# Two-layer routed expert feed-forward over two images with gating and mixing

A Trainium2 kernel in raw Bass, and a series of changes to it. Each change is traced through the code, then its result is given.

The kernel runs four units, two layers of two images, and each unit passes its routed token pairs through 36 tiles of 256 slots. Units 0 and 1 form one run of tiles 0 to 71, and units 2 and 3 form a second run of tiles 72 to 143. For each tile the gpsimd engine gathers rows, the tensor engine does `turn_x`, `up`, `down` and `turn_y`, the scalar engine copies or activates each result out of PSUM, and the gpsimd engine scatters the rows. Routing, mixing and stores are inserted between and within tile steps at the times listed in `WHEN`, and those that need `turn_ps` take its two banks in turn. Counting semaphores order everything, with each tile's waits computed from its number in the whole sequence.

## The inputs

The reference program's inputs, by name, type and shape:

~~~text
x: float32 [2, 128, 64, 64]
L0_conv_w1: float32 [128, 1, 64, 1]
L0_conv_w2: float32 [128, 1, 1, 64]
L0_conv_g1: float32 [128]
L0_conv_b1: float32 [128]
L0_conv_g2: float32 [128]
L0_conv_b2: float32 [128]
L0_conv_lw1: float32 [256, 128]
L0_conv_lb1: float32 [256]
L0_conv_lw2: float32 [128, 256]
L0_conv_lb2: float32 [128]
L0_ffn_Wr: float32 [8, 128]
L0_ffn_br: float32 [8]
L0_ffn_W1: float32 [8, 128, 512]
L0_ffn_b1: float32 [8, 512]
L0_ffn_W2: float32 [8, 512, 128]
L0_ffn_b2: float32 [8, 128]
L1_conv_w1: float32 [8, 128]
L1_conv_b1: float32 [8]
L1_conv_w2: float32 [128, 8]
L1_conv_b2: float32 [128]
L1_ffn_gate_w: float32 [128, 8]
L1_ffn_gate_b: float32 [8]
L1_ffn_w1: float32 [8, 128, 512]
L1_ffn_b1: float32 [8, 512]
L1_ffn_w2: float32 [8, 512, 128]
L1_ffn_b2: float32 [8, 128]
~~~

## The kernel

This version passes the check below. Parts that the changes do not touch are left out, as marked.

~~~python
from contextlib import ExitStack
import numpy as np
import concourse.bass as bass
from concourse import mybir
ALU = mybir.AluOpType
ACT = mybir.ActivationFunctionType
AX = mybir.AxisListType
F32 = mybir.dt.float32
BF16 = mybir.dt.bfloat16
I32 = mybir.dt.int32
U32 = mybir.dt.uint32
P = 128
IMAGES, SIDE = 2, 64
TOKENS = SIDE * SIDE
BLOCKS = TOKENS // P
GROUP = 4
GROUPS = BLOCKS // GROUP
EXPERTS, CHOICES, HIDDEN = 8, 2, 512
CHUNKS = HIDDEN // P
PAIRS = CHOICES * TOKENS
SLOTS = 256
HALVES = SLOTS // P
FULL = -((EXPERTS * P - PAIRS) // SLOTS)
SPLIT = -((2 * FULL - (PAIRS - EXPERTS) // P - EXPERTS) // HALVES)
TILES = FULL + SPLIT
LOADS = FULL + SPLIT * HALVES
EMPTY = 2 * PAIRS
RING = 4
W_RING = 6
QUARTERS = 4
KERNELS = 7
BANDS = 3
SHARED = SIDE * 3 // 4
UNITS = 4
HALF = BLOCKS // 2
BIAS = 2 * HIDDEN
EXPERT = BIAS + CHUNKS + 1
FIRST = 7 * P + 6
LATER = 3 * EXPERTS + 1
ROWS = 4 * P + 1
W_AHEAD = 4
G_AHEAD = 4
RUNS = [(0, 1), (2, 3)]
BY_SCALAR = [(3, 7), (1, 4, 7)]
BY_VECTOR = sum(GROUPS - len(groups) for groups in BY_SCALAR)
AFTER_UP, AFTER_DOWN = 0.3, 0.6
def mixing(b, read, state, norm, route, slots, rows, invert):
    u = 2 + b
    steps = [(read, "outputs", b, 0, 1, 2, 3)]
    steps += [(state[q], "mix_state", b, q) for q in range(QUARTERS)]
    steps += [(norm, "mix_norm", b, *range(QUARTERS)), (norm, "mix_score", b), (norm + AFTER_UP, "mix_score_out", b)]
    for half in range(2):
        steps += [(route[half], "route_turn", u, half), (route[half], "route_products", u, half)]
    steps += [(slots, "route_slots", u), (slots, "route_exp", u)]
    steps += [(rows[q], "route_rows", u, q) for q in range(QUARTERS)]
    steps += [(invert[i], "route_invert", u, *divmod(i, 2)) for i in range(2 * CHOICES)]
    return steps + [(rows[-1], "route_store", u)]
WHEN = [
    [(4, "route_turn", 1, 0), (6, "route_turn", 1, 1), (8, "route_products", 1, 0), (10, "route_products", 1, 1),
     (13, "route_exp", 1), (13.3, "route_slots", 1), (20, "route_invert", 1, 0, 0), (21, "route_invert", 1, 0, 1),
     (23, "route_invert", 1, 1, 0), (24, "route_invert", 1, 1, 1), (26, "route_store", 1)],
    mixing(0, read=3, state=(6, 7, 7.6, 8), norm=11, route=(28.6, 29.3), slots=32, rows=(31, 32.6, 33, 34),
           invert=(35.6, 36.6, 37, 38)),
    mixing(1, read=0, state=(2, 2.6, 3, 4), norm=5, route=(23.6, 24.3), slots=26.6, rows=(26, 27, 27.6, 28),
           invert=(29, 30, 30.6, 31)),
    [(8, "outputs", 2, 0), (10, "outputs", 2, 1), (12, "outputs", 2, 2), (14, "outputs", 2, 3),
     (24, "last_store", 0), (TILES + 2, "outputs", 3, *range(GROUPS)), (TILES + 2, "last_store", 1)],
]
class Count:
    def __init__(self, sem, eng):
        self.sem, self.eng, self.n = sem, eng, 0
    def step(self, ins=None):
        self.n += 1
        if ins is not None:
            ins.then_inc(self.sem, 1)
    def wait(self, back=0):
        self.eng.wait_ge(self.sem, self.n - back)
class Tile:
    def __init__(self, unit, j):
        self.s = unit * TILES + j
        run = next(r for r in RUNS if unit in r)
        self.first, self.last = run[0] * TILES, (run[-1] + 1) * TILES - 1
    def at(self, d=0):
        return divmod(self.s + d, TILES)
    def has(self, d=0):
        return self.first <= self.s + d <= self.last
    def old(self, d):
        return self.s + d >= 0
    def done(self, d=0, per=1, part=None):
        return (self.s + d) * per + (per if part is None else part)
    def slot(self, n, d=0):
        return (self.s + d) % n
    def landed(self, d=0, each=1):
        return ((self.s + d) // RING + 1) * 16 * each
    def parts(self, d=0):
        return HALVES if self.at(d)[1] >= FULL else 1
    def load(self, h=0, d=0):
        unit, at = self.at(d)
        return unit * LOADS + (at if at < FULL else FULL + HALVES * (at - FULL) + h)
def columns(t, d=0):
    n = t.parts(d)
    return [(h, slice(h * SLOTS // n, (h + 1) * SLOTS // n)) for h in range(n)]
def tile_of_load(n):
    unit, i = divmod(n, LOADS)
    return unit * TILES + (i if i < FULL else FULL + (i - FULL) // HALVES)
def tile_steps(unit, step, between):
    extra = 2 * ends_run(unit)
    def insert(at):
        if round(at, 1) in between:
            between[round(at, 1)]()
    for j in range(TILES + extra):
        insert(j)
        step(Tile(unit, j), lambda part, j=j: insert(j + part))
    if extra:
        insert(TILES + extra)
def begins_run(u):
    return any(u == r[0] for r in RUNS)
def ends_run(u):
    return any(u == r[-1] for r in RUNS)
def plan(u, **work):
    found = {}
    for at, name, *args in WHEN[u]:
        if name in work:
            at = round(at, 1)
            before = found.get(at)
            found[at] = (lambda before=before, f=work[name], args=args: (before and before(), f(*args)))
    return found
def build(nc, x, x_tokens, experts, first, later, rows, out):
    with ExitStack() as ctx:
        def sb(name, shape, dt=F32):
            return ctx.enter_context(nc.sbuf_tensor(name, shape, dt))
        def ps(name, shape, dt=F32):
            return ctx.enter_context(nc.psum_tensor(name, shape, dt))
        def sem(name):
            return ctx.enter_context(nc.semaphore(name))
        xn_rows = [nc.dram_tensor(f"xn_rows{u}", [TOKENS, P], F32).ap() for u in range(UNITS)]
        y_rows = [nc.dram_tensor(f"y_rows{u}", [PAIRS, P], F32).ap() for u in range(UNITS)]
# ... lines 138 to 224 left out
        def one_hots(u, k):
            lanes = shared if k == 0 else hT if u == 0 else work[1]
            blocks = hot_blocks if k == 0 else work[2]
            if lanes is hT:
                lanes = hT[:].rearrange("p a c s -> p (a c s)")
            return (lanes[:, 0:P * BLOCKS // 2].bitcast(BF16).rearrange("p (g q t) -> p g q t", g=GROUPS, t=GROUP),
                    blocks[:, 0:TILES * HALVES * BLOCKS].bitcast(BF16)
                    .rearrange("p (g a q t) -> p g a q t", a=2, g=GROUPS, t=GROUP))
        xT_ps = ps("xT_ps", [P, 512])
        h_ps = [ps(f"h_ps{i}", [P, 2, SLOTS]) for i in range(2)]
        yT_ps = ps("yT_ps", [P, 512])
        yr_ps = ps("yr_ps", [P, 4, P])
        turn_ps = ps("turn_ps", [P, 2, 512])
        acc_ps = ps("acc_ps", [P, 512])
        s_par = sem("params_loaded")
        s_first = sem("gate_parameters_loaded")
        s_x = [sem(f"image{b}_loaded") for b in range(IMAGES)]
        s_x_tok = [[sem(f"image{b}_tokens{q}_loaded") for q in range(QUARTERS)] for b in range(IMAGES)]
        s_const = sem("constants_made")
        s_own = sem("vector_steps")
# ... lines 245 to 249 left out
        s_ln_act = sem("group_normalised_by_scalar")
        s_ln = sem("normalised_group_for_tensor")
        s_state = sem("state_for_tensor")
        s_exp_in = sem("exp_input_ready")
        s_exp = sem("exp_done")
        s_stats = sem("token_statistics_ready")
        s_mul = sem("product_with_line_weights_made")
        s_sum = sem("product_with_line_weights_summed")
        s_xn = sem("normalised_rows_ready")
        s_xn_st = [sem(f"normalised_rows_stored{u}") for u in range(UNITS)]
        s_experts = sem("tile_experts_ready")
        s_rows = sem("tile_rows_ready")
        s_hot = sem("one_hots_ready")
        s_hot_used = sem("one_hots_used")
        s_gath = [sem(f"gathered{i}") for i in range(RING)]
        s_w = [sem(f"weights_loaded{i}") for i in range(W_RING)]
        s_xt_ps = sem("x_turned")
# ... lines 267 to 279 left out
        PARAMETERS = 2
        IDENT, CONSTS = 2, 18
        BANKS = (1 + 2 * GROUPS + 3) + UNITS * (GROUPS + 2) + IMAGES * (2 * GROUPS + 2)
        def quarter(q):
            return slice(q * BLOCKS // QUARTERS, (q + 1) * BLOCKS // QUARTERS)
        def pieces(u):
            return GROUPS if u == UNITS - 1 else QUARTERS
        def piece(u, q):
            return slice(q * BLOCKS // pieces(u), (q + 1) * BLOCKS // pieces(u))
        def combined(u):
            return BY_VECTOR + 2 * IMAGES * GROUPS + (u - IMAGES) * GROUPS
        def groups_of(*quarters):
            return [g for q in quarters for g in range(q * GROUPS // QUARTERS, (q + 1) * GROUPS // QUARTERS)]
        def banks_read(eng, n):
            for i in range(2):
                eng.wait_ge(s_freed[i], (n + 1 - i) // 2 + 1)
        block = ctx.enter_context(nc.Block())
        @block.sync
        def _(sp):
            loads = [0]
            def load_weights(upto):
                while loads[0] < upto:
# ... lines 302 to 306 left out
                    if n >= W_RING:
                        sp.wait_ge(s_y_sb, tile_of_load(n - W_RING) + 1)
                    e = sp.value_load(tile_expert[b][0:1, bass.ds(i, 1)], min_val=0, max_val=EXPERTS - 1)
                    w = n % W_RING
# ... lines 311 to 313 left out
            def store_normalised(u):
                for q in range(QUARTERS):
                    sp.wait_ge(s_xn, u * QUARTERS + q + 1)
                    sp.dma_start(xn_rows[u].rearrange("(p t) c -> p t c", t=BLOCKS)[:, quarter(q), :],
                                 work_tok[0][:, quarter(q), :]).then_inc(s_xn_st[u], 16)
            def load_outputs(u, *quarters):
                if quarters[0] == 0:
                    last = Tile(u, TILES - 1)
                    for d in range(RING):
                        sp.wait_ge(s_scat[last.slot(RING, -d)], last.landed(-d, HALVES))
                    sp.wait_ge(s_buf, u + 1)
                for q in quarters:
# ... lines 326 to 329 left out
            def store_image(b):
                u = UNITS - IMAGES + b
                for q in range(pieces(u)):
                    sp.wait_ge(s_ln, combined(u) + (q + 1) * GROUPS // pieces(u))
                    sp.dma_start(out[b][:, piece(u, q), :], tok[b][:, piece(u, q), :]).then_inc(s_done, 16)
            def weights(u):
                end = LOADS * (next(r[-1] for r in RUNS if u in r) + 1)
                def step(t, mid):
                    if t.has():
                        load_weights(min(end, t.load(t.parts() - 1) + 1 + W_AHEAD))
                tile_steps(u, step, plan(u, route_store=store_normalised, outputs=load_outputs, last_store=store_image))
            sp.dma_start(par[:], later).then_inc(s_par, 16)
            sp.dma_start(par_e[:], rows).then_inc(s_par, 16)
            for b in range(IMAGES):
                for q in range(QUARTERS):
                    sp.dma_start(tok[b][:, quarter(q), :], x_tokens[b][:, quarter(q), :]).then_inc(s_x_tok[b][q], 16)
            sp.dma_start(shared[:, 0:FIRST], first).then_inc(s_first, 16)
            for b in range(IMAGES):
                sp.dma_start(state[b][:], x[b].rearrange("c h w -> c (h w)")).then_inc(s_x[b], 16)
            store_normalised(0)
            for u in range(UNITS):
                weights(u)
            sp.wait_ge(s_done, 16 * sum(pieces(u) for u in range(UNITS - IMAGES, UNITS)))
        @block.gpsimd
        def _(pool):
            big = dict(allow_small_or_imprecise_dtypes=True)
            pool.memset(ident[:], 0.0).then_inc(s_const, 1)
            pool.wait_ge(s_const, 1)
            pool.affine_select(out=ident[:], in_=ident[:], compare_op=ALU.not_equal, fill=1.0, base=0,
                               pattern=[[-1, P]], channel_multiplier=1).then_inc(s_const, 1)
            pool.memset(ones[:], 1.0).then_inc(s_const, 1)
            pool.memset(half_no[:], 1.0).then_inc(s_const, 1)
            pool.memset(resets[:], 1.0).then_inc(s_const, 1)
            pool.wait_ge(s_const, IDENT + 3)
            pool.affine_select(out=before[:], in_=ones[:], compare_op=ALU.is_ge, fill=0.0, base=-1,
                               pattern=[[1, P]], channel_multiplier=-1).then_inc(s_const, 1)
            for b in range(IMAGES):
                pool.affine_select(out=half_no[:, b:b + 1], in_=half_no[:, b:b + 1], compare_op=ALU.is_ge, fill=0.0,
                                   base=(P // 2 - 1, -P // 2)[b], pattern=[[0, 1]], channel_multiplier=2 * b - 1) \
                    .then_inc(s_const, 1)
            pool.memset(resets[:, :, 0:1], 0.0).then_inc(s_const, 1)
            pool.iota(lane[:], [[1, P], [0, GROUP]], base=0, channel_multiplier=0, **big).then_inc(s_const, 1)
            pool.iota(block_no[:], [[1, TILES * HALVES], [0, GROUP]], base=0, channel_multiplier=0, **big).then_inc(s_const, 1)
            pool.iota(seat_no[:, 0:FULL], [[HALVES, FULL]], base=0, channel_multiplier=0, **big).then_inc(s_const, 1)
            pool.iota(seat_no[:, FULL:LOADS], [[1, LOADS - FULL]], base=HALVES * FULL, channel_multiplier=0, **big) \
                .then_inc(s_const, 1)
            pool.memset(unit_step[:], 1.0).then_inc(s_const, 1)
            pool.iota(row_hi[:], [[TOKENS, CHOICES]], base=0, channel_multiplier=BLOCKS, **big).then_inc(s_const, 1)
            pool.iota(row_lo[:], [[1, BLOCKS]], base=1, channel_multiplier=0, **big).then_inc(s_const, 1)
            pool.iota(rank_no[:], [[-1, EXPERTS]], base=EXPERTS, channel_multiplier=0, **big).then_inc(s_const, 1)
            pool.iota(step_no[:], [[1, KERNELS]], base=0, channel_multiplier=0, **big).then_inc(s_const, 1)
            def gather(t, d):
                s = t.slot(RING, d)
                unit, at = t.at(d)
                if t.old(d - RING):
                    pool.wait_ge(s_xt_ps, t.done(d - RING))
                for h in range(HALVES):
                    pool.indirect_dma_start(xg[:, s, h, :], None, xn_rows[unit],
                                            bass.IndirectOffsetOnAxis(ap=tile_rows[unit % 2][:, at, 0, h:h + 1], axis=0)) \
                        .then_inc(s_gath[s], 16)
            def scatter(t, d):
                s = t.slot(RING, d)
                unit, at = t.at(d)
                pool.wait_ge(s_yr_sb, t.done(d))
                for h in range(HALVES):
                    pool.indirect_dma_start(y_rows[unit],
                                            bass.IndirectOffsetOnAxis(ap=tile_rows[unit % 2][:, at, 1, h:h + 1], axis=0),
                                            yr[:, s, h, :], None, bounds_check=PAIRS - 1, oob_is_err=False) \
                        .then_inc(s_scat[s], 16)
            for u in range(UNITS):
                if begins_run(u):
                    pool.wait_ge(s_rows, u + 1)
                    pool.wait_ge(s_xn_st[u], 16 * QUARTERS)
                    for d in range(G_AHEAD):
                        gather(Tile(u, 0), d)
                def step(t, mid):
                    if t.has(G_AHEAD):
                        if t.at(G_AHEAD) == (u + 1, 0):
                            pool.wait_ge(s_rows, u + 2)
                            pool.wait_ge(s_xn_st[u + 1], 16 * QUARTERS)
                        gather(t, G_AHEAD)
                    if t.has(-2):
                        scatter(t, -2)
                tile_steps(u, step, plan(u))
        @block.scalar
        def _(act):
            turned = Count(s_turned, act)
            def next_bank():
                s = turned.n % 2
                turned.step()
                turned.wait()
                return s, turn_ps[:, s, :]
            def to_tokens(b, *parts):
                for g in [g for part in parts for g in range(part * GROUPS // 2, (part + 1) * GROUPS // 2)]:
                    s, bank = next_bank()
                    act.activation(tok[b][:, g * GROUP:(g + 1) * GROUP, :], bank.rearrange("p (t c) -> p t c", t=GROUP),
                                   ACT.Copy).then_inc(s_freed[s], 1)
            def copy_group(dst, g, sums=None):
                s, bank = next_bank()
                more = {} if sums is None else dict(accum_out=sums[:, g:g + 1])
                act.activation(dst[:, g * 512:(g + 1) * 512], bank, ACT.Copy, **more).then_inc(s_freed[s], 1)
            def to_channels(dst, *parts, sums=None):
                for g in groups_of(*parts):
                    copy_group(dst, g, sums)
            def copy_x(t, d):
                act.wait_ge(s_xt_ps, t.done(d))
                if t.old(d - 2):
                    act.wait_ge(s_h_ps, t.done(d - 2, 2))
                act.activation(xT[:, t.slot(2, d), :], xT_ps[:, 0:SLOTS], ACT.Copy).then_inc(s_xt_sb, 1)
            def activate(t):
                s = t.slot(2)
                unit, at = t.at()
                if t.old(-2):
                    act.wait_ge(s_y_ps, t.done(-2))
                func = ACT.Gelu if unit // IMAGES else ACT.Gelu_apprx_tanh
                for c in range(CHUNKS):
                    if c % 2 == 0:
                        act.wait_ge(s_h_ps, t.done(0, 2, c // 2 + 1))
                    for h, cols in columns(t):
                        ins = act.activation(hT[:, s, c, cols], h_ps[c // 2][:, c % 2, cols], func,
                                             bias=expert[:, t.load(h) % W_RING, BIAS + c:BIAS + c + 1])
                    if c % 2:
                        ins.then_inc(s_h_sb, 1)
            def copy_y(t, d):
                s = t.slot(2, d)
                act.wait_ge(s_y_ps, t.done(d))
                if t.old(d - 2):
                    act.wait_ge(s_yr_ps, t.done(d - 2))
                for h, cols in columns(t, d):
                    ins = act.activation(yT[:, s, cols], yT_ps[:, cols], ACT.Identity,
                                         bias=expert[:, t.load(h, d) % W_RING, EXPERT - 1:EXPERT])
                ins.then_inc(s_y_sb, 1)
            def copy_rows(t, d):
                s = t.slot(RING, d)
                if t.old(d - RING):
                    act.wait_ge(s_scat[s], t.landed(d - RING, HALVES))
                act.wait_ge(s_yr_ps, t.done(d))
                act.activation(yr[:, s, :, :], yr_ps[:, 0:HALVES, :], ACT.Copy).then_inc(s_yr_sb, 1)
            def route_exp(u):
                act.wait_ge(s_exp_in, 2 + u)
                act.activation(prob[:], za[:], ACT.Exp).then_inc(s_exp, 1)
                turned.n += 2
            def route_turn(u, *parts):
                to_tokens(u % IMAGES, *parts)
            def route_rows(u, *parts):
                if parts[0] == 0:
                    if u:
                        act.wait_ge(s_xn_st[u - 1], 16 * QUARTERS)
                    act.wait_ge(s_stats, u + 2)
                for part in parts:
                    for t in range(BLOCKS)[quarter(part)]:
# ... lines 481 to 483 left out
            def mix_state(b, *parts):
                to_channels(state[b], *parts)
            def mix_norm(b, *parts):
                to_channels(work[1], *parts, sums=gap_parts)
            def mix_score(b):
                turned.n += 2
            def last_products():
                u = UNITS - 1
                for q in range(pieces(u)):
                    act.wait_ge(s_y_in[u][q], 16 * CHOICES)
                    for t in range(BLOCKS)[piece(u, q)]:
                        ins = act.activation(work_tok[CHOICES][:, t, :], work_tok[CHOICES][:, t, :], ACT.Copy,
                                             scale=share[u % IMAGES][:, CHOICES - 1, t:t + 1])
                    ins.then_inc(s_shared, 1)
            def tiles(u):
                if begins_run(u):
                    copy_x(Tile(u, 0), 0)
                def step(t, mid):
                    if t.has(1):
                        copy_x(t, 1)
                    if t.has(0):
                        activate(t)
                    mid(AFTER_UP)
                    if t.has(-1):
                        copy_y(t, -1)
                    mid(AFTER_DOWN)
                    if t.has(-2):
                        copy_rows(t, -2)
                tile_steps(u, step, plan(u, route_turn=route_turn, route_exp=route_exp, mix_state=mix_state, mix_norm=mix_norm,
                                              route_rows=route_rows, mix_score=mix_score))
            turned.n += 1
            act.wait_ge(s_stats, 1)
            for b in range(IMAGES):
                for g in BY_SCALAR[b]:
                    for t in range(g * GROUP, (g + 1) * GROUP):
# ... lines 519 to 524 left out
            turned.n += 2
            act.wait_ge(s_exp_in, 1)
            act.activation(soft[:, 0, :], turn_ps[0:IMAGES, (turned.n - 1) % 2, 0:P], ACT.Exp, bias=soft_s[:, 1:2],
                           accum_out=soft_s[:, 2:3]).then_inc(s_exp, 1)
# ... lines 529 to 537 left out
        def _(pe):
            used = [0]
            def use():
                n = used[0]
                used[0] += 1
                pe.wait_ge(s_freed[n % 2], n // 2 + 1)
                return turn_ps[:, n % 2, :]
            def turn_blocks(source, group, to_tokens=True):
                bank = use()
                for k in range(GROUP):
                    t = group * GROUP + k
                    mm = pe.transpose(bank[:, k * P:(k + 1) * P], source(t), ident[:])
                mm.then_inc(s_turned, 1)
            def channel(b):
                return lambda t: state[b][:, t * P:(t + 1) * P]
            def route_turn(u, *parts):
                for part in parts:
                    pe.wait_ge(s_state, 2 * u + 1 + part)
                    for g in range(part * GROUPS // 2, (part + 1) * GROUPS // 2):
                        turn_blocks(channel(u % IMAGES), g)
            def route_products(u, *parts):
# ... lines 559 to 564 left out
                if parts[-1] == 1:
                    mm.then_inc(s_acc, 1)
            def route_slots(u):
                wait_ready()
                for lhs in (before, ones):
                    bank = use()
                    pe.matmul(bank[:, 0:EXPERTS * BLOCKS], lhs[:], chosen_any[:].rearrange("p e t -> p (e t)"),
                              start=True, stop=True).then_inc(s_turned, 1)
            def route_invert(u, k, half):
# ... lines 574 to 577 left out
                for t in range(half * HALF, (half + 1) * HALF):
                    mm = pe.matmul(acc_ps[:, 0:2 * n], hot_lane[:, t // GROUP, :, t % GROUP],
                                   hot_block[:, t // GROUP, :, :, t % GROUP]
                                   .rearrange("p a q -> p (a q)"), start=(k == 0 and t == 0),
                                   stop=(k == CHOICES - 1 and t == BLOCKS - 1))
                mm.then_inc(s_hot_used, 1)
            ready = [0]
            def wait_ready():
                ready[0] += 1
                pe.wait_ge(s_ready, ready[0])
            def turn_x(t, d):
                pe.wait_ge(s_gath[t.slot(RING, d)], t.landed(d, HALVES))
                if t.old(d - 1):
                    pe.wait_ge(s_xt_sb, t.done(d - 1))
                for h in range(HALVES):
                    mm = pe.transpose(xT_ps[:, h * P:(h + 1) * P], xg[:, t.slot(RING, d), h, :], ident[:])
                mm.then_inc(s_xt_ps, 1)
            def up(t):
                pe.wait_ge(s_xt_sb, t.done())
                for h in range(t.parts()):
                    pe.wait_ge(s_w[t.load(h) % W_RING], (t.load(h) // W_RING + 1) * 16)
                for c in range(CHUNKS):
                    if c % 2 == 0 and t.old(-1):
                        pe.wait_ge(s_h_sb, t.done(-1, 2, c // 2 + 1))
                    for h, cols in columns(t):
                        mm = pe.matmul(h_ps[c // 2][:, c % 2, cols], expert[:, t.load(h) % W_RING, c * P:(c + 1) * P],
                                       xT[:, t.slot(2), cols], start=True, stop=True)
                    if c % 2:
                        mm.then_inc(s_h_ps, 1)
            def down(t, d):
                s = t.slot(2, d)
                if t.old(d - 1):
                    pe.wait_ge(s_y_sb, t.done(d - 1))
                for h, cols in columns(t, d):
                    for c in range(CHUNKS):
                        if c % 2 == 0 and h == 0:
                            pe.wait_ge(s_h_sb, t.done(d, 2, c // 2 + 1))
                        mm = pe.matmul(yT_ps[:, cols], expert[:, t.load(h, d) % W_RING, HIDDEN + c * P:HIDDEN + (c + 1) * P],
                                       hT[:, s, c, cols], start=(c == 0), stop=(c == CHUNKS - 1))
                mm.then_inc(s_y_ps, 1)
            def turn_y(t, d):
                s = t.slot(2, d)
                pe.wait_ge(s_y_sb, t.done(d))
                if t.old(d - 1):
                    pe.wait_ge(s_yr_sb, t.done(d - 1))
                for h in range(HALVES):
                    mm = pe.transpose(yr_ps[:, h, :], yT[:, s, h * P:(h + 1) * P], ident[:])
                mm.then_inc(s_yr_ps, 1)
            def mix_state(b, *parts):
                turn_back(lambda t: tok[b][:, t, :], groups_of(*parts))
            def mix_norm(b, *parts):
                turn_back(lambda t: work_tok[0][:, t, :], groups_of(*parts))
            def mix_score(b):
                wait_ready()
                bank = use()
                pe.matmul(bank[0:EXPERTS, 0:1], mix_w1T, gap[:], start=True, stop=True).then_inc(s_turned, 1)
            def mix_score_out(b):
                wait_ready()
                bank = use()
                pe.matmul(bank[:, 0:1], mix_w2T, mix_h[:], start=True, stop=True).then_inc(s_turned, 1)
            def tiles(u):
                if begins_run(u):
                    turn_x(Tile(u, 0), 0)
                def step(t, mid):
                    if t.has(1):
                        turn_x(t, 1)
                    if t.has(0):
                        up(t)
                    mid(AFTER_UP)
                    if t.has(-1):
                        down(t, -1)
                    mid(AFTER_DOWN)
                    if t.has(-2):
                        turn_y(t, -2)
                tile_steps(u, step, plan(u, route_turn=route_turn, route_products=route_products,
                                             route_slots=route_slots,
                                             route_invert=route_invert, mix_state=mix_state, mix_norm=mix_norm, mix_score=mix_score,
                                             mix_score_out=mix_score_out))
            ln = [0]
            def turn_back(source, groups=range(GROUPS)):
                for g in groups:
                    ln[0] += 1
                    pe.wait_ge(s_ln, ln[0])
                    turn_blocks(source, g)
# ... lines 662 to 664 left out
            for layer in range(2):
                mm = pe.transpose(bank[:, layer * EXPERTS:(layer + 1) * EXPERTS], router[:, layer, :],
                                  ident[0:EXPERTS, 0:EXPERTS])
            mm.then_inc(s_turned, 1)
            by_scalar = [0]
            def turn_first(b):
                for g in range(GROUPS):
                    if g in BY_SCALAR[b]:
                        by_scalar[0] += 1
                        pe.wait_ge(s_ln_act, by_scalar[0])
                    else:
                        ln[0] += 1
                        pe.wait_ge(s_ln, ln[0])
                    turn_blocks(lambda t: tok[b][:, t, :], g)
            turn_first(0)
            turn_first(1)
            chunk = TOKENS // GROUPS
            def add_slabs(bank, slab):
                for g in range(GROUPS):
                    mm = pe.matmul(bank, ident[:], slab(g), start=(g == 0), stop=(g == GROUPS - 1))
                mm.then_inc(s_sum, 1)
            pe.wait_ge(s_mul, 1)
            add_slabs(h_ps[0][:].rearrange("p a s -> p (a s)"), lambda g: tok_flat[0][:, g * chunk:(g + 1) * chunk])
            pe.wait_ge(s_mul, 2)
            add_slabs(yT_ps[:].rearrange("p (h w) -> p h w", h=SIDE),
                      lambda g: by_row[0][:, :, g * SIDE // GROUPS:(g + 1) * SIDE // GROUPS])
            pe.wait_ge(s_mul, 3)
            add_slabs(h_ps[1][:].rearrange("p a s -> p (a s)"), lambda g: tok_flat[1][:, g * chunk:(g + 1) * chunk])
            pe.wait_ge(s_const, CONSTS)
            pe.wait_ge(s_first, 16)
            wait_ready()
            bank = use()
            for j in range(2):
                for k in range(IMAGES):
                    mm = pe.matmul(bank[:, j * IMAGES:(j + 1) * IMAGES], lw1[:, k, j * P:(j + 1) * P], dots_in[:, k, :],
                                   start=(k == 0), stop=(k == IMAGES - 1))
            mm.then_inc(s_turned, 1)
            wait_ready()
            bank = use()
            pe.matmul(bank[0:IMAGES, 0:P], unit_step[0:1, 0:IMAGES], gate_b2, start=True, stop=False)
            for j in range(2):
                mm = pe.matmul(bank[0:IMAGES, 0:P], hid[:, j, :], lw2T[:, j, :], start=False, stop=(j == 1))
            mm.then_inc(s_turned, 1)
            wait_ready()
            bank = use()
            pe.transpose(bank[:, 0:IMAGES], soft[:, 1, :], ident[0:IMAGES, 0:IMAGES]).then_inc(s_turned, 1)
            route_turn(0, 0, 1)
            route_products(0, 0, 1)
# ... lines 713 to 719 left out
        def _(dve):
# ... lines 721 to 723 left out
            def op(ins):
                own.step(ins)
                own.wait()
            def read():
                bank = turned.n % 2
                turned.step()
                turned.wait()
                return turn_ps[:, bank, :]
            def rsqrt(v, y, tmp):
                op(dve.tensor_scalar(tmp.bitcast(I32), v.bitcast(I32), 1, None, ALU.logical_shift_right))
                op(dve.tensor_scalar(y.bitcast(I32), tmp.bitcast(I32), -1.0, float(0x5F3759DF), ALU.mult, ALU.add))
                for _ in range(3):
                    op(dve.tensor_tensor(tmp, y, y, ALU.mult))
                    op(dve.scalar_tensor_tensor(tmp, tmp, -0.5, v, ALU.mult, ALU.mult))
                    op(dve.scalar_tensor_tensor(y, tmp, 1.5, y, ALU.add, ALU.mult))
            def moments(st, n, m, v, tmp, eps):
                op(dve.tensor_tensor(tmp, st[:, :, 1], st[:, :, 4], ALU.subtract))
                op(dve.tensor_tensor(m, st[:, :, 1], st[:, :, 4], ALU.add))
                op(dve.tensor_scalar(m, m, 0.5, None, ALU.mult))
                op(dve.scalar_tensor_tensor(tmp, tmp, 0.25, tmp, ALU.mult, ALU.mult))
                op(dve.tensor_tensor(v, st[:, :, 2], st[:, :, 5], ALU.add))
                op(dve.scalar_tensor_tensor(v, v, 1.0 / (2 * n), tmp, ALU.mult, ALU.add))
                op(dve.tensor_scalar(v, v, eps, None, ALU.add))
            def token_stats(eps, to=rstd):
                moments(stats[:], P // 2, mean[:], var[:], tmp_s[:], eps)
                rsqrt(var[:], to[:], tmp_s[:])
            def set_shift(to=shift, scale=rstd):
                op(dve.scalar_tensor_tensor(to[:], mean[:], -1.0, scale[:], ALU.mult, ALU.mult))
                dve.sem_inc(s_stats, 1)
            def to_tokens(b):
                for g in range(GROUPS):
                    s = turned.n % 2
                    turned.step()
                    dve.wait_ge(s_freed[s], (turned.n - 1) // 2 + 2)
                    for t in range(g * GROUP, (g + 1) * GROUP):
                        ins = dve.bn_stats(stats[:, t, :], tok[b][:, t, :])
                op(ins)
            def to_channels(groups=GROUPS):
                turned.n += groups
                banks_read(dve, turned.n)
            def normalise(src, dst):
                for g in range(GROUPS):
                    for t in range(g * GROUP, (g + 1) * GROUP):
                        ins = dve.tensor_scalar(dst[:, t, :], src[:, t, :], mean[:, t:t + 1], rstd[:, t:t + 1],
                                                ALU.subtract, ALU.mult)
                    groups.step(ins)
            def bc(ap, shape):
                return ap.to_broadcast(shape)
# ... lines 772 to 803 left out
            for b in range(IMAGES):
                turned.n += GROUPS
                banks_read(dve, turned.n)
                img, by_h = (m.rearrange("p (h w) -> p h w", h=SIDE) for m in (work[b][:], tok_flat[b]))
                dve.tensor_tensor(by_h, img, bc(conv_w[:, 0, :].unsqueeze(2), [P, SIDE, SIDE]), ALU.mult).then_inc(s_mul, 1)
                ins = dve.tensor_tensor(by_row[b], img, bc(conv_w[:, 1, :].unsqueeze(1), [P, SIDE, SIDE]), ALU.mult)
                if b == 0:
                    ins.then_inc(s_mul, 1)
                else:
                    op(ins)
            op(dve.tensor_reduce(lines[:, 1, 1, :], by_row[1], AX.X, ALU.add))
            summed = ((lines[:, 0, 0, :], h_ps[0][:].rearrange("p a (h w) -> p w (a h)", w=SIDE)),
                      (lines[:, 1, 0, :], yT_ps[:].rearrange("p (h w) -> p h w", h=SIDE)),
                      (lines[:, 0, 1, :], h_ps[1][:].rearrange("p a (h w) -> p w (a h)", w=SIDE)))
            for n, (line, slab) in enumerate(summed):
                dve.wait_ge(s_sum, n + 1)
                op(dve.tensor_reduce(line, slab, AX.X, ALU.add))
            for k in range(2):
                op(dve.bn_stats(stats[:, k, :], lines[:, k, :, :].rearrange("p b s -> p (b s)")))
            moments(stats[:, 0:2, :], SIDE, mean[:, 0:2], var[:, 0:2], tmp_s[:, 0:2], 1e-5)
            rsqrt(var[:, 0:2], rstd[:, 0:2], tmp_s[:, 0:2])
# ... lines 825 to 853 left out
            def halves():
                for q in range(2):
                    yield slice(q * TOKENS // 2, (q + 1) * TOKENS // 2)
            def add_gated(b):
                dve.wait_ge(s_x[b], 16)
                for half in halves():
                    dve.scalar_tensor_tensor(state[b][:, half], work[b][:, half], gate[:, b:b + 1],
                                             state[b][:, half], ALU.mult, ALU.add).then_inc(s_state, 1)
            def one_hot(k):
                op(dve.tensor_reduce(top[:, 1, :], zb[:], AX.X, ALU.max))
                op(dve.tensor_tensor(chosen[:, k, :, :].rearrange("p e t -> p t e"), zb[:],
                                     bc(top[:, 1, :].unsqueeze(2), [P, BLOCKS, EXPERTS]), ALU.is_equal))
            def route(u):
                layer, b = divmod(u, IMAGES)
                hot = u % 2
# ... lines 869 to 871 left out
                if u:
                    dve.wait_ge(s_xn, u * QUARTERS)
                token_stats(1e-5)
                set_shift()
# ... lines 876 to 946 left out
                        def by_group(row):
                            return row.rearrange("p (g t) -> p g t", t=GROUP)[:, gs, :].unsqueeze(2)
# ... lines 949 to 984 left out
                if u == 1:
                    dve.wait_ge(s_xn_st[0], 16 * QUARTERS)
                    for q in range(QUARTERS):
                        for t in range(BLOCKS)[quarter(q)]:
# ... lines 989 to 1009 left out
            def mix(b):
                for t in range(BLOCKS):
                    ins = dve.bn_stats(stats[:, t, :], tok[b][:, t, :])
                op(ins)
                dve.wait_ge(s_xn_st[1 + b], 16 * QUARTERS)
                token_stats(1e-6)
                normalise(tok[b], work_tok[0])
# ... lines 1017 to 1023 left out
                def bands(low, high, n=BANDS):
                    edges = [low + i * (high - low) // n for i in range(n + 1)]
                    return [slice(a, b) for a, b in zip(edges, edges[1:])]
                def grow_across(low=0, high=SIDE, n=BANDS):
                    for r in bands(low, high, n):
                        dve.tensor_tensor(across[:, r, 1:last], pool_in[:, r, 0:edge], pool_in[:, r, 2:SIDE], ALU.max)
                    op(dve.tensor_copy(across[:, low:high, 0:SIDE:last], pool_in[:, low:high, 1:last:edge - 1]))
                def grow_down(low=0, high=SIDE, n=BANDS):
                    for r in bands(max(low, 1), min(high, last), n):
                        ins = dve.tensor_tensor(pool_in[:, r, :], across[:, r.start - 1:r.stop - 1, :],
                                                across[:, r.start + 1:r.stop + 1, :], ALU.max)
                    rows = slice(0 if low == 0 else last, SIDE if high == SIDE else 1, last)
                    inner = slice(1 if low == 0 else edge, last if high == SIDE else 2, edge - 1)
                    op(dve.tensor_copy(pool_in[:, rows, :], across[:, inner, :]))
                def with_centre(to):
                    for r in bands(0, SIDE):
                        ins = dve.tensor_tensor(to[:, r, :], across[:, r, :], pool_in[:, r, :], ALU.max)
                    op(ins)
                def add_weighted(k, low=0, high=SIDE, n=BANDS):
                    for r in bands(low, high, n):
                        part = slice(r.start * SIDE, r.stop * SIDE)
                        ins = dve.scalar_tensor_tensor(state[b][:, part], work[1][:, part], mix_hot[:, 0, k:k + 1],
                                                       state[b][:, part], ALU.mult, ALU.add)
                    return ins
# ... lines 1048 to 1091 left out
LAYERS = [("L0_ffn_W1", "L0_ffn_b1", "L0_ffn_W2", "L0_ffn_b2"), ("L1_ffn_w1", "L1_ffn_b1", "L1_ffn_w2", "L1_ffn_b2")]
def laid_out(inputs):
# ... lines 1094 to 1105 left out
    later = np.concatenate([np.tile(a["L0_ffn_br"][None], (P, 1)), np.tile(a["L1_ffn_gate_b"][None], (P, 1)),
                            a["L1_conv_w1"].T, a["L1_conv_b2"][:, None]], axis=1)
    rows = np.concatenate([a["L0_ffn_Wr"], a["L1_ffn_gate_w"].T, a["L1_conv_w2"].T, a["L1_conv_b1"][:, None],
                           np.tile(a["L0_conv_lb2"][None], (EXPERTS, 1))], axis=1)
    x_tokens = a["x"].reshape(IMAGES, P, BLOCKS, P).transpose(0, 3, 2, 1)
    return dict(x=a["x"], x_tokens=x_tokens, experts=experts, first=first, later=later, rows=rows)
def kernel(**inputs):
# ... lines 1113 to 1116 left out
    for name, a in laid_out(inputs).items():
        a = np.ascontiguousarray(a)
        arrays[f"in_{name}"] = a
        args[name] = nc.dram_tensor(f"in_{name}", a.shape, mybir.dt.from_np(a.dtype), kind="ExternalInput").ap()
    out = nc.dram_tensor("out_0", (IMAGES, P, BLOCKS, P), F32, kind="ExternalOutput").ap()
# ... lines 1122 to 1126 left out
~~~

## The check

Each version is built for the chip and then run in the instruction-level simulator with its race detector on. The run must end, and the outputs must be finite and agree with the reference within bounds. A version can fail by a data race (a PSUM bank conflict among them), a semaphore race, a deadlock, NaN or inf, wrong values, a read of memory that it has not written, or a refusal by the build. The simulator fills memory that was never written with NaN and refuses most reads of bytes that still belong to an earlier tile.

## Change 1, to the kernel above

This one passes the check and is taken as given; some later changes start from it.

~~~diff
--- before.py
+++ after.py
@@ -26,7 +26,7 @@
 LOADS = FULL + SPLIT * HALVES
 EMPTY = 2 * PAIRS
 RING = 4
-W_RING = 6
+W_RING = 8
 QUARTERS = 4
 KERNELS = 7
 BANDS = 3
@@ -38,8 +38,9 @@
 FIRST = 7 * P + 6
 LATER = 3 * EXPERTS + 1
 ROWS = 4 * P + 1
-W_AHEAD = 4
+W_AHEAD = 6
 G_AHEAD = 4
+G_FIRST = 2
 RUNS = [(0, 1), (2, 3)]
 BY_SCALAR = [(3, 7), (1, 4, 7)]
 BY_VECTOR = sum(GROUPS - len(groups) for groups in BY_SCALAR)
@@ -59,10 +60,10 @@
     [(4, "route_turn", 1, 0), (6, "route_turn", 1, 1), (8, "route_products", 1, 0), (10, "route_products", 1, 1),
      (13, "route_exp", 1), (13.3, "route_slots", 1), (20, "route_invert", 1, 0, 0), (21, "route_invert", 1, 0, 1),
      (23, "route_invert", 1, 1, 0), (24, "route_invert", 1, 1, 1), (26, "route_store", 1)],
-    mixing(0, read=3, state=(6, 7, 7.6, 8), norm=11, route=(28.6, 29.3), slots=32, rows=(31, 32.6, 33, 34),
-           invert=(35.6, 36.6, 37, 38)),
-    mixing(1, read=0, state=(2, 2.6, 3, 4), norm=5, route=(23.6, 24.3), slots=26.6, rows=(26, 27, 27.6, 28),
-           invert=(29, 30, 30.6, 31)),
+    mixing(0, read=3, state=(6, 7, 7.6, 8), norm=11, route=(28, 28.3), slots=30.3, rows=(30, 31, 31.6, 33),
+           invert=(33, 33.3, 34, 34.3)),
+    mixing(1, read=2, state=(4, 5, 5.6, 6), norm=7, route=(25, 25.6), slots=28, rows=(27.3, 28.6, 29.3, 30),
+           invert=(30.3, 30.6, 31, 31.3)),
     [(8, "outputs", 2, 0), (10, "outputs", 2, 1), (12, "outputs", 2, 2), (14, "outputs", 2, 3),
      (24, "last_store", 0), (TILES + 2, "outputs", 3, *range(GROUPS)), (TILES + 2, "last_store", 1)],
 ]
@@ -86,6 +87,8 @@
         return self.first <= self.s + d <= self.last
     def old(self, d):
         return self.s + d >= 0
+    def drains(self):
+        return self.last <= self.s <= self.last + 1
     def done(self, d=0, per=1, part=None):
         return (self.s + d) * per + (per if part is None else part)
     def slot(self, n, d=0):
@@ -396,11 +399,16 @@
                                             bass.IndirectOffsetOnAxis(ap=tile_rows[unit % 2][:, at, 1, h:h + 1], axis=0),
                                             yr[:, s, h, :], None, bounds_check=PAIRS - 1, oob_is_err=False) \
                         .then_inc(s_scat[s], 16)
+            def begin(u, ahead):
+                pool.wait_ge(s_rows, u + 1)
+                pool.wait_ge(s_xn_st[u], 16 * QUARTERS)
+                for d in ahead:
+                    gather(Tile(u, 0), d)
             for u in range(UNITS):
                 if begins_run(u):
-                    pool.wait_ge(s_rows, u + 1)
-                    pool.wait_ge(s_xn_st[u], 16 * QUARTERS)
-                    for d in range(G_AHEAD):
+                    if u == 0:
+                        begin(u, range(G_FIRST))
+                    for d in range(G_FIRST, G_AHEAD):
                         gather(Tile(u, 0), d)
                 def step(t, mid):
                     if t.has(G_AHEAD):
@@ -408,6 +416,8 @@
                             pool.wait_ge(s_rows, u + 2)
                             pool.wait_ge(s_xn_st[u + 1], 16 * QUARTERS)
                         gather(t, G_AHEAD)
+                    if t.s == t.last + 1 and u + 1 < UNITS:
+                        begin(u + 1, range(G_FIRST))
                     if t.has(-2):
                         scatter(t, -2)
                 tile_steps(u, step, plan(u))
@@ -507,8 +517,10 @@
                     if t.has(-1):
                         copy_y(t, -1)
                     mid(AFTER_DOWN)
-                    if t.has(-2):
+                    if t.has(-2) and t.s <= t.last:
                         copy_rows(t, -2)
+                    if t.drains():
+                        copy_rows(t, -1)
                 tile_steps(u, step, plan(u, route_turn=route_turn, route_exp=route_exp, mix_state=mix_state, mix_norm=mix_norm,
                                               route_rows=route_rows, mix_score=mix_score))
             turned.n += 1
@@ -647,8 +659,10 @@
                     if t.has(-1):
                         down(t, -1)
                     mid(AFTER_DOWN)
-                    if t.has(-2):
+                    if t.has(-2) and t.s <= t.last:
                         turn_y(t, -2)
+                    if t.drains():
+                        turn_y(t, -1)
                 tile_steps(u, step, plan(u, route_turn=route_turn, route_products=route_products,
                                              route_slots=route_slots,
                                              route_invert=route_invert, mix_state=mix_state, mix_norm=mix_norm, mix_score=mix_score,
~~~

## Change 2, on top of change 1

~~~diff
--- before.py
+++ after.py
@@ -233,10 +233,10 @@
             return (lanes[:, 0:P * BLOCKS // 2].bitcast(BF16).rearrange("p (g q t) -> p g q t", g=GROUPS, t=GROUP),
                     blocks[:, 0:TILES * HALVES * BLOCKS].bitcast(BF16)
                     .rearrange("p (g a q t) -> p g a q t", a=2, g=GROUPS, t=GROUP))
-        xT_ps = ps("xT_ps", [P, 512])
+        xT_ps = ps("xT_ps", [P, 2, SLOTS])
         h_ps = [ps(f"h_ps{i}", [P, 2, SLOTS]) for i in range(2)]
-        yT_ps = ps("yT_ps", [P, 512])
-        yr_ps = ps("yr_ps", [P, 4, P])
+        yT_ps = ps("yT_ps", [P, 2, SLOTS])
+        yr_ps = ps("yr_ps", [P, 2, HALVES, P])
         turn_ps = ps("turn_ps", [P, 2, 512])
         acc_ps = ps("acc_ps", [P, 512])
         s_par = sem("params_loaded")
@@ -445,7 +445,7 @@
                 act.wait_ge(s_xt_ps, t.done(d))
                 if t.old(d - 2):
                     act.wait_ge(s_h_ps, t.done(d - 2, 2))
-                act.activation(xT[:, t.slot(2, d), :], xT_ps[:, 0:SLOTS], ACT.Copy).then_inc(s_xt_sb, 1)
+                act.activation(xT[:, t.slot(2, d), :], xT_ps[:, t.slot(2, d), :], ACT.Copy).then_inc(s_xt_sb, 1)
             def activate(t):
                 s = t.slot(2)
                 unit, at = t.at()
@@ -466,7 +466,7 @@
                 if t.old(d - 2):
                     act.wait_ge(s_yr_ps, t.done(d - 2))
                 for h, cols in columns(t, d):
-                    ins = act.activation(yT[:, s, cols], yT_ps[:, cols], ACT.Identity,
+                    ins = act.activation(yT[:, s, cols], yT_ps[:, s, cols], ACT.Identity,
                                          bias=expert[:, t.load(h, d) % W_RING, EXPERT - 1:EXPERT])
                 ins.then_inc(s_y_sb, 1)
             def copy_rows(t, d):
@@ -474,7 +474,7 @@
                 if t.old(d - RING):
                     act.wait_ge(s_scat[s], t.landed(d - RING, HALVES))
                 act.wait_ge(s_yr_ps, t.done(d))
-                act.activation(yr[:, s, :, :], yr_ps[:, 0:HALVES, :], ACT.Copy).then_inc(s_yr_sb, 1)
+                act.activation(yr[:, s, :, :], yr_ps[:, t.slot(2, d), :, :], ACT.Copy).then_inc(s_yr_sb, 1)
             def route_exp(u):
                 act.wait_ge(s_exp_in, 2 + u)
                 act.activation(prob[:], za[:], ACT.Exp).then_inc(s_exp, 1)
@@ -599,10 +599,10 @@
                 pe.wait_ge(s_ready, ready[0])
             def turn_x(t, d):
                 pe.wait_ge(s_gath[t.slot(RING, d)], t.landed(d, HALVES))
-                if t.old(d - 1):
-                    pe.wait_ge(s_xt_sb, t.done(d - 1))
+                if t.old(d - 2):
+                    pe.wait_ge(s_xt_sb, t.done(d - 2))
                 for h in range(HALVES):
-                    mm = pe.transpose(xT_ps[:, h * P:(h + 1) * P], xg[:, t.slot(RING, d), h, :], ident[:])
+                    mm = pe.transpose(xT_ps[:, t.slot(2, d), h * P:(h + 1) * P], xg[:, t.slot(RING, d), h, :], ident[:])
                 mm.then_inc(s_xt_ps, 1)
             def up(t):
                 pe.wait_ge(s_xt_sb, t.done())
@@ -618,22 +618,22 @@
                         mm.then_inc(s_h_ps, 1)
             def down(t, d):
                 s = t.slot(2, d)
-                if t.old(d - 1):
-                    pe.wait_ge(s_y_sb, t.done(d - 1))
+                if t.old(d - 2):
+                    pe.wait_ge(s_y_sb, t.done(d - 2))
                 for h, cols in columns(t, d):
                     for c in range(CHUNKS):
                         if c % 2 == 0 and h == 0:
                             pe.wait_ge(s_h_sb, t.done(d, 2, c // 2 + 1))
-                        mm = pe.matmul(yT_ps[:, cols], expert[:, t.load(h, d) % W_RING, HIDDEN + c * P:HIDDEN + (c + 1) * P],
+                        mm = pe.matmul(yT_ps[:, s, cols], expert[:, t.load(h, d) % W_RING, HIDDEN + c * P:HIDDEN + (c + 1) * P],
                                        hT[:, s, c, cols], start=(c == 0), stop=(c == CHUNKS - 1))
                 mm.then_inc(s_y_ps, 1)
             def turn_y(t, d):
                 s = t.slot(2, d)
                 pe.wait_ge(s_y_sb, t.done(d))
-                if t.old(d - 1):
-                    pe.wait_ge(s_yr_sb, t.done(d - 1))
+                if t.old(d - 2):
+                    pe.wait_ge(s_yr_sb, t.done(d - 2))
                 for h in range(HALVES):
-                    mm = pe.transpose(yr_ps[:, h, :], yT[:, s, h * P:(h + 1) * P], ident[:])
+                    mm = pe.transpose(yr_ps[:, s, h, :], yT[:, s, h * P:(h + 1) * P], ident[:])
                 mm.then_inc(s_yr_ps, 1)
             def mix_state(b, *parts):
                 turn_back(lambda t: tok[b][:, t, :], groups_of(*parts))
@@ -700,7 +700,7 @@
             pe.wait_ge(s_mul, 1)
             add_slabs(h_ps[0][:].rearrange("p a s -> p (a s)"), lambda g: tok_flat[0][:, g * chunk:(g + 1) * chunk])
             pe.wait_ge(s_mul, 2)
-            add_slabs(yT_ps[:].rearrange("p (h w) -> p h w", h=SIDE),
+            add_slabs(yT_ps[:].rearrange("p a (h w) -> p (a h) w", w=SIDE // GROUPS),
                       lambda g: by_row[0][:, :, g * SIDE // GROUPS:(g + 1) * SIDE // GROUPS])
             pe.wait_ge(s_mul, 3)
             add_slabs(h_ps[1][:].rearrange("p a s -> p (a s)"), lambda g: tok_flat[1][:, g * chunk:(g + 1) * chunk])
@@ -827,7 +827,7 @@
                     op(ins)
             op(dve.tensor_reduce(lines[:, 1, 1, :], by_row[1], AX.X, ALU.add))
             summed = ((lines[:, 0, 0, :], h_ps[0][:].rearrange("p a (h w) -> p w (a h)", w=SIDE)),
-                      (lines[:, 1, 0, :], yT_ps[:].rearrange("p (h w) -> p h w", h=SIDE)),
+                      (lines[:, 1, 0, :], yT_ps[:].rearrange("p a (h w) -> p (a h) w", w=SIDE // GROUPS)),
                       (lines[:, 0, 1, :], h_ps[1][:].rearrange("p a (h w) -> p w (a h)", w=SIDE)))
             for n, (line, slab) in enumerate(summed):
                 dve.wait_ge(s_sum, n + 1)
~~~

The change splits `xT_ps`, `yT_ps` and `yr_ps` into two slots each and lets `turn_x`, `down` and `turn_y` wait on the tile two back. Two things are to be checked: whether the tensor engine never writes a bank of these buffers while the scalar engine reads that bank, and whether the new `yT_ps` views in `add_slabs` and `summed` address the same 64 rows of eight.

`xT_ps` is `[P, 2, SLOTS]` in fp32, so its two slots take 2 × 256 × 4 = 2048 bytes per partition, exactly one PSUM bank. The first `turn_x` writes tile 0 into slot 0, and `copy_x` reads that slot after `s_xt_ps` reaches 1. In step 0 the tensor engine then calls `turn_x(t, 1)` for tile 1. There `t.old(d - 2)` tests 0 + 1 - 2 = -1, so no wait on `s_xt_sb` is issued and only `s_gath[1]` at 32 holds the write.

Nothing orders that write to slot 1 after the scalar engine's read of slot 0. The Trainium skill, "PSUM — Partial Sum Buffer", states that two engines on one bank and quadrant collide even at disjoint columns, and both accesses span 128 partitions. `yT_ps` and `yr_ps` carry the same fault, but `down` and `turn_y` first run in steps 1 and 2, so `xT_ps` is met first.

In the new `yT_ps` views row `(a h)` starts at 256a + 8h = 8(32a + h), the same 64 rows of eight. The views hold; the bank does not.

Verdict: it fails with a data race.

Result: the version failed with a data race.

~~~text
PsumBankConflict: PSUM bank conflict (core 0): PE WRITE(xT_ps) and the earlier Activation READ(xT_ps) both use PSUM bank 0, partitions 0-31, and nothing orders them: the earlier instruction is Activation instruction #79 and engine PE is only synchronized with Activation instructions through #78. Two engines may not access one 2048-byte PSUM bank within the same 32-partition quadrant at the same time, reads included and whether or not their bytes overlap (here partitions 0-127 on Activation and 0-127 on PE): the bank is one single-ported RAM per partition and the hardware does not arbitrate. On trn2 the NEFF runs to completion and NRT reports TRAINIUM_NC_ERROR_TYPE_PSUM_COLLISION (NRT_EXEC_COMPLETED_WITH_ERR, code 1004), a colliding read can return corrupted data and a colliding Activation or DVE write is mostly dropped; measured for every pairing of a PE write, an Activation read or write and a DVE read or write in one block, clean across quadrants and across banks. Order the two with a semaphore wait, or put them on different banks. (neuron-cc's scheduler fences such pairs, in a pass concourse does not run; Tile serializes the accesses to each PSUM bank.)
[cut]
~~~

## Change 3, on top of change 1

~~~diff
--- before.py
+++ after.py
@@ -233,10 +233,11 @@
             return (lanes[:, 0:P * BLOCKS // 2].bitcast(BF16).rearrange("p (g q t) -> p g q t", g=GROUPS, t=GROUP),
                     blocks[:, 0:TILES * HALVES * BLOCKS].bitcast(BF16)
                     .rearrange("p (g a q t) -> p g a q t", a=2, g=GROUPS, t=GROUP))
-        xT_ps = ps("xT_ps", [P, 512])
+        turned_ps = ps("turned_ps", [P, 2, SLOTS])
+        xT_ps = turned_ps[:, 0, :]
+        yr_ps = turned_ps[:, 1, :].rearrange("p (h c) -> p h c", h=HALVES)
         h_ps = [ps(f"h_ps{i}", [P, 2, SLOTS]) for i in range(2)]
-        yT_ps = ps("yT_ps", [P, 512])
-        yr_ps = ps("yr_ps", [P, 4, P])
+        yT_ps = [ps(f"yT_ps{i}", [P, 512]) for i in range(2)]
         turn_ps = ps("turn_ps", [P, 2, 512])
         acc_ps = ps("acc_ps", [P, 512])
         s_par = sem("params_loaded")
@@ -466,7 +467,7 @@
                 if t.old(d - 2):
                     act.wait_ge(s_yr_ps, t.done(d - 2))
                 for h, cols in columns(t, d):
-                    ins = act.activation(yT[:, s, cols], yT_ps[:, cols], ACT.Identity,
+                    ins = act.activation(yT[:, s, cols], yT_ps[s][:, cols], ACT.Identity,
                                          bias=expert[:, t.load(h, d) % W_RING, EXPERT - 1:EXPERT])
                 ins.then_inc(s_y_sb, 1)
             def copy_rows(t, d):
@@ -509,10 +510,10 @@
                 if begins_run(u):
                     copy_x(Tile(u, 0), 0)
                 def step(t, mid):
+                    if t.has(0):
+                        activate(t)
                     if t.has(1):
                         copy_x(t, 1)
-                    if t.has(0):
-                        activate(t)
                     mid(AFTER_UP)
                     if t.has(-1):
                         copy_y(t, -1)
@@ -601,6 +602,9 @@
                 pe.wait_ge(s_gath[t.slot(RING, d)], t.landed(d, HALVES))
                 if t.old(d - 1):
                     pe.wait_ge(s_xt_sb, t.done(d - 1))
+                rows = -1 if t.s + d == t.first else d - 4
+                if t.old(rows):
+                    pe.wait_ge(s_yr_sb, t.done(rows))
                 for h in range(HALVES):
                     mm = pe.transpose(xT_ps[:, h * P:(h + 1) * P], xg[:, t.slot(RING, d), h, :], ident[:])
                 mm.then_inc(s_xt_ps, 1)
@@ -618,13 +622,13 @@
                         mm.then_inc(s_h_ps, 1)
             def down(t, d):
                 s = t.slot(2, d)
-                if t.old(d - 1):
-                    pe.wait_ge(s_y_sb, t.done(d - 1))
+                if t.old(d - 2):
+                    pe.wait_ge(s_y_sb, t.done(d - 2))
                 for h, cols in columns(t, d):
                     for c in range(CHUNKS):
                         if c % 2 == 0 and h == 0:
                             pe.wait_ge(s_h_sb, t.done(d, 2, c // 2 + 1))
-                        mm = pe.matmul(yT_ps[:, cols], expert[:, t.load(h, d) % W_RING, HIDDEN + c * P:HIDDEN + (c + 1) * P],
+                        mm = pe.matmul(yT_ps[s][:, cols], expert[:, t.load(h, d) % W_RING, HIDDEN + c * P:HIDDEN + (c + 1) * P],
                                        hT[:, s, c, cols], start=(c == 0), stop=(c == CHUNKS - 1))
                 mm.then_inc(s_y_ps, 1)
             def turn_y(t, d):
@@ -632,6 +636,7 @@
                 pe.wait_ge(s_y_sb, t.done(d))
                 if t.old(d - 1):
                     pe.wait_ge(s_yr_sb, t.done(d - 1))
+                pe.wait_ge(s_xt_sb, min(t.s + 1, t.last) + 1)
                 for h in range(HALVES):
                     mm = pe.transpose(yr_ps[:, h, :], yT[:, s, h * P:(h + 1) * P], ident[:])
                 mm.then_inc(s_yr_ps, 1)
@@ -651,10 +656,10 @@
                 if begins_run(u):
                     turn_x(Tile(u, 0), 0)
                 def step(t, mid):
+                    if t.has(0):
+                        up(t)
                     if t.has(1):
                         turn_x(t, 1)
-                    if t.has(0):
-                        up(t)
                     mid(AFTER_UP)
                     if t.has(-1):
                         down(t, -1)
@@ -700,7 +705,7 @@
             pe.wait_ge(s_mul, 1)
             add_slabs(h_ps[0][:].rearrange("p a s -> p (a s)"), lambda g: tok_flat[0][:, g * chunk:(g + 1) * chunk])
             pe.wait_ge(s_mul, 2)
-            add_slabs(yT_ps[:].rearrange("p (h w) -> p h w", h=SIDE),
+            add_slabs(yT_ps[0][:].rearrange("p (h w) -> p h w", h=SIDE),
                       lambda g: by_row[0][:, :, g * SIDE // GROUPS:(g + 1) * SIDE // GROUPS])
             pe.wait_ge(s_mul, 3)
             add_slabs(h_ps[1][:].rearrange("p a s -> p (a s)"), lambda g: tok_flat[1][:, g * chunk:(g + 1) * chunk])
@@ -827,7 +832,7 @@
                     op(ins)
             op(dve.tensor_reduce(lines[:, 1, 1, :], by_row[1], AX.X, ALU.add))
             summed = ((lines[:, 0, 0, :], h_ps[0][:].rearrange("p a (h w) -> p w (a h)", w=SIDE)),
-                      (lines[:, 1, 0, :], yT_ps[:].rearrange("p (h w) -> p h w", h=SIDE)),
+                      (lines[:, 1, 0, :], yT_ps[0][:].rearrange("p (h w) -> p h w", h=SIDE)),
                       (lines[:, 0, 1, :], h_ps[1][:].rearrange("p a (h w) -> p w (a h)", w=SIDE)))
             for n, (line, slab) in enumerate(summed):
                 dve.wait_ge(s_sum, n + 1)
~~~

The change puts `xT_ps` and `yr_ps` in one buffer, `turned_ps`, gives `yT_ps` two buffers, and moves `up` and `activate` ahead of `turn_x` and `copy_x`. Two things are to be checked: whether the waits on `s_yr_sb` and `s_xt_sb` keep tensor writes and scalar reads of `turned_ps` apart, and whether the new order lets every wait on both engines be met.

`turned_ps` is 2048 bytes per partition, one bank, so every tensor write there must follow every earlier scalar read. In step s the writes come as `turn_x` of s+1, then `turn_y` of s-2. `turn_x` waits for `s_xt_sb` s+1 and, with `rows` = -3, for `s_yr_sb` s-2, which is `copy_rows` of s-3, the tile that step s-1 turned. `turn_y` waits for `s_xt_sb` s+2 and `s_yr_sb` s-2. In the drain `min(t.s + 1, t.last) + 1` stays at 72, and the second run's first `turn_x` has `rows` = -1, so it waits for `s_yr_sb` 72. The accesses alternate strictly.

For the new order, `up(s)` needs `copy_x(s)` from step s-1 and `activate(s-1)`. `activate(s)` needs `up(s)` and `down(s-2)`. Then `copy_x(s+1)` follows `turn_x(s+1)`, whose waits name `copy_x(s)` and `copy_rows(s-3)`, both earlier on the scalar queue.

`turn_y(s-2)` needs `copy_x(s+1)`, which precedes `copy_y` and `copy_rows` in step s. `down` now alternates two separate `yT_ps` banks and waits for the copy two tiles back. No circle closes.

Verdict: it passes the check.

Result: the version passed the check.

## Change 4, on top of change 1

~~~diff
--- before.py
+++ after.py
@@ -416,8 +416,6 @@
                             pool.wait_ge(s_rows, u + 2)
                             pool.wait_ge(s_xn_st[u + 1], 16 * QUARTERS)
                         gather(t, G_AHEAD)
-                    if t.s == t.last + 1 and u + 1 < UNITS:
-                        begin(u + 1, range(G_FIRST))
                     if t.has(-2):
                         scatter(t, -2)
                 tile_steps(u, step, plan(u))
@@ -517,10 +515,8 @@
                     if t.has(-1):
                         copy_y(t, -1)
                     mid(AFTER_DOWN)
-                    if t.has(-2) and t.s <= t.last:
+                    if t.has(-2):
                         copy_rows(t, -2)
-                    if t.drains():
-                        copy_rows(t, -1)
                 tile_steps(u, step, plan(u, route_turn=route_turn, route_exp=route_exp, mix_state=mix_state, mix_norm=mix_norm,
                                               route_rows=route_rows, mix_score=mix_score))
             turned.n += 1
~~~

The change removes the drain-time call of `begin` from the gpsimd engine and returns the scalar engine's `copy_rows` to a lag of two steps throughout. Two things are to be checked: whether every tile of the second run is still gathered, after `s_rows` and `s_xn_st` are reached, and whether the tensor engine's early `turn_y` calls still pair with `copy_rows` without a cycle of waits.

The gpsimd loop calls `begin` only under `if u == 0:` once the drain-time call is gone. At the start of unit 2 the code runs `for d in range(G_FIRST, G_AHEAD):`, so its first gather is tile 74, with `d` = 2. That gather's one wait is the ring wait, `s_xt_ps` at 71. It reads `tile_rows[unit % 2]`, which is `tile_rows[0]`, the buffer unit 0 used and unit 2 refills. The last wait on `s_rows` on this queue was for 2, before tile 36 was gathered. Nothing on this queue waits for 3, so this read is unordered against the vector engine's write of unit 2's rows. `s_xn_st[2]` is unawaited too.

Tiles 72 and 73 are also never gathered, so `turn_x` of tile 72 would wait for ever on `s_gath[0]` at 608. The unordered read is issued before that matters.

At the other place, `turn_y` of tiles 70 and 71 runs in steps 71 and 72 and waits for `s_yr_sb` 70 and 71. The scalar engine supplies these by `copy_rows` of 69 and 70 in the same steps. No circle forms there; the race stands.

Verdict: it fails with a data race.

Result: the version failed with a data race.

~~~text
RaceCondition: Single-core race (core 0)
READ(tile_rows0) without proper synchronization with prior op WRITE(tile_rows0) which is DVE instruction #831, but this READ is only synchronized with DVE instructions through #817.
Prior Instruction I-13685 : DVE TensorScalarPtr wait:S[vector_steps]>=377 out=[dt.uint32@tile_rows0_set:[[144, 128], [4, 36], [1, 2]]] in=[dt.float32@rows_f_set+72:[[144, 128], [1, 72]], 4095] op0=AluOpType.min reverse0=False op1=AluOpType.bypass reverse1=False apply_transpose=False is_tensor_scalar_addr=False is_scalar_tensor_tensor=False is_tensor_tensor_scan=False negate_second_output=False  update:S[vector_steps]++1
[cut]
~~~

## Change 5, on top of change 1

~~~diff
--- before.py
+++ after.py
@@ -517,10 +517,8 @@
                     if t.has(-1):
                         copy_y(t, -1)
                     mid(AFTER_DOWN)
-                    if t.has(-2) and t.s <= t.last:
+                    if t.has(-2):
                         copy_rows(t, -2)
-                    if t.drains():
-                        copy_rows(t, -1)
                 tile_steps(u, step, plan(u, route_turn=route_turn, route_exp=route_exp, mix_state=mix_state, mix_norm=mix_norm,
                                               route_rows=route_rows, mix_score=mix_score))
             turned.n += 1
~~~

The change returns the scalar engine's `copy_rows` to a lag of two steps throughout, while the tensor engine keeps its earlier `turn_y` calls at the end of a run. Two things are to be checked: whether `turn_y` overwrites `yr_ps` only after `copy_rows` has read the previous tile, and whether the drain's waits on `s_yr_ps`, `s_yr_sb` and `s_scat` form no cycle.

At the end of the first run the tensor engine issues `turn_y` for tiles 69 and 70 in step 71 and for tile 71 in step 72. The scalar engine now issues `copy_rows` for 69, 70 and 71 in steps 71, 72 and 73. `turn_y` of tile n waits for `s_yr_sb` at n, which is reached only after `copy_rows` of n-1 has read `yr_ps`. The wait is by count, so the different lag leaves the overwrite ordered.

For a circle, follow the drain. `turn_y(70)` needs `copy_y(70)` and `copy_rows(69)`, both in scalar step 71, and the latter needs only `turn_y(69)` and scatter 65. `copy_y(71)` in step 72 needs `down(71)` and `s_yr_ps` 70. `copy_rows(70)` needs `turn_y(70)` and scatter 66; then `turn_y(71)` proceeds, and `copy_rows(71)` needs it and scatter 67.

Scatters 65 to 67 were issued in gpsimd steps 67 to 69, ahead of `begin` in step 72. Unit 2's scheduled routing steps end at 34.3, before either late copy. Steps 143 to 145 repeat the same waits 72 tiles later, so every wait is met.

Verdict: it passes the check.

Result: the version passed the check.

## Change 6, on top of change 1

~~~diff
--- before.py
+++ after.py
@@ -399,16 +399,11 @@
                                             bass.IndirectOffsetOnAxis(ap=tile_rows[unit % 2][:, at, 1, h:h + 1], axis=0),
                                             yr[:, s, h, :], None, bounds_check=PAIRS - 1, oob_is_err=False) \
                         .then_inc(s_scat[s], 16)
-            def begin(u, ahead):
-                pool.wait_ge(s_rows, u + 1)
-                pool.wait_ge(s_xn_st[u], 16 * QUARTERS)
-                for d in ahead:
-                    gather(Tile(u, 0), d)
             for u in range(UNITS):
                 if begins_run(u):
-                    if u == 0:
-                        begin(u, range(G_FIRST))
-                    for d in range(G_FIRST, G_AHEAD):
+                    pool.wait_ge(s_rows, u + 1)
+                    pool.wait_ge(s_xn_st[u], 16 * QUARTERS)
+                    for d in range(G_AHEAD):
                         gather(Tile(u, 0), d)
                 def step(t, mid):
                     if t.has(G_AHEAD):
@@ -416,8 +411,6 @@
                             pool.wait_ge(s_rows, u + 2)
                             pool.wait_ge(s_xn_st[u + 1], 16 * QUARTERS)
                         gather(t, G_AHEAD)
-                    if t.s == t.last + 1 and u + 1 < UNITS:
-                        begin(u + 1, range(G_FIRST))
                     if t.has(-2):
                         scatter(t, -2)
                 tile_steps(u, step, plan(u))
~~~

The change removes `begin` and issues all of a run's first `G_AHEAD` gathers at the start of the run, after waits on `s_rows` and `s_xn_st`. Two things are to be checked: whether each tile is gathered exactly once and in the order that `s_gath` counts, and whether the tensor and scalar engines can finish the earlier run's drain without the second run's gathers.

In the first run the start gathers tiles 0 to 3, and each step with `t.has(G_AHEAD)` gathers `t.s` + 4, giving 4 to 71. At unit 2 the loop over `range(G_AHEAD)` gathers 72 to 75, and the steps from 72 to 139 gather 76 to 143. Each tile appears once and in rising order. Slot `s % 4` gains 32 per tile from two DMAs of 16, so tile 72 brings `s_gath[0]` to (72 // 4 + 1) × 32 = 608, the number `turn_x` waits for. The waits for `s_rows` 3 and `s_xn_st[2]` 64 stand before all four gathers.

The drain is steps 71 to 73. There `t.has(1)` is false, so neither `turn_x` nor `copy_x` is called and no wait on `s_gath` occurs. `up`, `activate`, `down`, `copy_y`, `turn_y` and `copy_rows` wait only on each other's counts, on `copy_x` and the weights of tile 71, and on scatters up to 67.

The gpsimd queue issues scatters 70 and 71 in steps 72 and 73, then meets the waits for unit 2. Unit 2's scheduled routing steps end at 34.3 of unit 1 on the tensor engine and 33 on the scalar engine and SP, before any engine waits on tile 72. Nothing is held back.

Verdict: it passes the check.

Result: the version passed the check.

## Change 7, on top of change 5

~~~diff
--- before.py
+++ after.py
@@ -657,10 +657,8 @@
                     if t.has(-1):
                         down(t, -1)
                     mid(AFTER_DOWN)
-                    if t.has(-2) and t.s <= t.last:
+                    if t.has(-2):
                         turn_y(t, -2)
-                    if t.drains():
-                        turn_y(t, -1)
                 tile_steps(u, step, plan(u, route_turn=route_turn, route_products=route_products,
                                              route_slots=route_slots,
                                              route_invert=route_invert, mix_state=mix_state, mix_norm=mix_norm, mix_score=mix_score,
~~~

The change returns the tensor engine's `turn_y` to a lag of two steps at the end of a run, as the scalar engine's `copy_rows` already has. Two things are to be checked: whether every tile of a run receives exactly one `turn_y` and one `copy_rows`, in matching order, and whether `copy_y` and `turn_y` in the drain wait only on counts that earlier steps supply.

`tile_steps` gives unit 1 steps 36 to 73, two past `t.last` = 71. With `if t.has(-2):` on both engines, steps 2 to 73 call `turn_y` and `copy_rows` for tiles 0 to 71, once each and rising. The second run's steps 74 to 145 do the same for 72 to 143, since at 72 and 73 a `Tile` of unit 2 has `first` = 72. `copy_rows` of n waits for `s_yr_ps` n+1 and `turn_y` of n waits for `s_yr_sb` n, so the calls alternate.

In step 72 `down(71)` waits for `s_y_sb` 71, given by `copy_y(70)` in step 71, and for `s_h_sb` 143 and 144 from `activate(71)`. `copy_y(71)` then waits for `s_y_ps` 72 and `s_yr_ps` 70, the latter from `turn_y(69)` in step 71. `turn_y(70)` needs `s_y_sb` 71 and `s_yr_sb` 70, both from scalar step 71.

In step 73 `turn_y(71)` needs `s_y_sb` 72 and `s_yr_sb` 71, both from scalar step 72. `copy_rows` of 69 to 71 needs scatters 65 to 67, issued in gpsimd steps 67 to 69. Every count comes from an earlier call.

Verdict: it passes the check.

Result: the version passed the check.
